# A change to a kernel

A Trainium2 kernel in raw Bass. Each change is traced through the code before it is run; then its result is given, and at the end why.

## The inputs

From the reference program:

~~~python
kernel_name = 'mk_audio_tower_d1_tok_aud1d512_r4_067c72'
~~~

The reference program's inputs, by name, type and shape:

~~~text
x: float32 [32, 40000]
L0_ffn_Wq: float32 [512, 128]
L0_ffn_bq: float32 [512]
L0_ffn_ln_g: float32 [64]
L0_ffn_ln_b: float32 [64]
L0_ffn_keys0: float32 [64, 32]
L0_ffn_keys1: float32 [64, 32]
L0_ffn_expert_down: float32 [4096, 128]
L0_ffn_expert_up: float32 [4096, 128]
~~~

## The kernel

This version passes the check below. Parts that the changes do not touch are left out, as marked.

~~~python
from contextlib import ExitStack
import numpy as np
import concourse.bass as bass
from concourse import mybir
F32 = mybir.dt.float32
BF16 = mybir.dt.bfloat16
I32 = mybir.dt.int32
U32 = mybir.dt.uint32
ALU = mybir.AluOpType
ACT = mybir.ActivationFunctionType
AX = mybir.AxisListType
D = 128
B, LEN = 32, 40000
NF = LEN // D + 1
TAIL = LEN - (NF - 1) * D
PAIRS = B // 2
PT = 2 * NF
NT = 5
START = [0, 128, 256, 384, PT - 128]
NTILES = PAIRS * NT
CH = [(0, 128), (128, 128), (256, NF - 256)]
H, QD, HALF, KEYS, TOP = 8, 64, 32, 64, 16
CAND = [(0, 1, 16, 0), (1, 1, 8, 16), (2, 2, 5, 24), (4, 4, 3, 34), (8, 8, 1, 46)]
NC = 54
NC8 = 38
FOLD = [(slice(34, 38), 0, 12), (slice(38, 42), 0, 8), (slice(42, 46), 0, 4), (slice(50, 54), 0, 4),
        (slice(46, 50), 1, 4), (slice(32, 34), 1, 12)]
NX, NY = 32, 4
NS = 4
NG, NQ = 4, 32
PICKED = -1000.0
SHIFT = 64.0
BASE = 768.0
RSQRT_MAGIC = float(0x5F3759DF)
RING = [0, 1, 0, 1, 2]
F_USES = [
# ... lines 37 to 39 left out
READ = {"VAR": ("stat_full", 1, 1), "ST0": ("stdT_full", 2, 1), "ST1": ("stdT_full", 2, 2)}
# ... lines 41 to 50 left out
def ring_use(k, t):
    return 2 * k + t // 2 if t < NT - 1 else k
def after(eng, sem, value):
    if isinstance(value, int) and value <= 0:
        return
    eng.wait_ge(sem, value)
def exists(k, t, lag):
    return not isinstance(k, int) or 0 <= NT * k + t - lag < NTILES
def build(nc, x, Wq, bq, ln_g, ln_b, keys0, keys1, down, up, ident_d, dct_d, indc_d, sel_d, row8_d, sel3_d, out):
    h2_dram = nc.dram_tensor("h2_scratch", [B * NF, D], F32).ap()
    out_rows = out.rearrange("b f d -> (b f) d")
    ctx = ExitStack()
    with ctx:
        def sb(name, shape, dt=F32):
            return ctx.enter_context(nc.sbuf_tensor(name, shape, dt))
        def pb(name, shape):
            return ctx.enter_context(nc.psum_tensor(name, shape, F32))
        def sem(name):
            return ctx.enter_context(nc.semaphore(name))
# ... lines 70 to 80 left out
        WK = sb("WK", [128, 1024])
        bKs = sb("bKs", [81, 1024], BF16)
        WB = sb("WB", [128, 16])
# ... lines 84 to 96 left out
        KB = sb("KB", [128, 256])
        DT = sb("DT", [128, 128])
# ... lines 99 to 104 left out
        E = sb("E", [128, 2, 3, NF])
# ... lines 106 to 158 left out
        bw = sb("bw", [128, 3, 3 * NY, 256], BF16)
        alpha = sb("alpha", [128, 3, 2, 128, NQ], BF16)
        WD = sb("WD", [128, 3, 3 * NY, NQ])
        ws = sb("ws", [128, NY, NQ])
        GL = sb("GL", [128, NY, NT, NQ])
        G = sb("G", [128, NY, NQ])
# ... lines 165 to 167 left out
        GLn = E[:, 0, :, :].rearrange("p c q -> p (c q)")[:, 0:NY * NT * NQ]
        spare = alpha[:, 0, :, :, :].rearrange("p a m q -> p (a m q)").bitcast(F32)
        wq_in = spare[:, 0:512].rearrange("p (c d) -> p c d", c=4)
        bqB = spare[:, 512:1024]
        gbq = spare[:, 1024:1536]
        kp = spare[0:64, 1536:2048].rearrange("p (c d) -> p c d", c=4)
        sel = spare[0:9, 2048:2560]
        row8 = spare[0:9, 2560:3072]
        bm1 = spare[0:9, 3072:3584]
        down_in = spare[:, 3584:3712]
        spare1 = alpha[:, 1, :, :, :].rearrange("p a m q -> p (a m q)").bitcast(F32)
        WgN = spare1[:, 0:512].rearrange("p (c d) -> p c d", c=4)
        BmT = spare1[:, 512:548].rearrange("p (c h) -> p c h", c=4)
        tmpb = spare1[:, 1024:1536]
        bkr = spare1[0:9, 1536:2560]
        sel3 = spare1[0:9, 2560:2803]
        WgT = spare1[:, 2880:3392]
        Bm = spare1[0:9, 3392:3904]
        gB = spare1[:, 3904:3968]
        bB = spare1[:, 3968:4032]
        spare2 = alpha[:, 2, :, :, :].rearrange("p a m q -> p (a m q)")
        bk = spare2[0:9, 0:3072].rearrange("p (j n) -> p j n", j=3)
        sel3b = spare2[0:9, 3072:3315].rearrange("p (j n) -> p j n", j=3)
        bsq = spare1[:, 2816:2880]
        SC = pb("SC", [128, 1024])
        U = pb("U", [128, 512])
        EB = pb("EB", [128, 512])
        STE = EB[:, 0:256]
        QB = [pb(f"QB{i}", [128, 512]) for i in range(2)]
        FO = QB[1][:, 384:512]
        FB = [pb(f"FB{i}", [128, 512]) for i in range(2)]
        names = """loaded zeroed wqT_full bmean_full wmean_full wcT_full bqc_in_full gbq_full bm_half bqT_full kss_part
            kseed_full knewton kn_full kbT_full dT_full weights_ready x_full xT_copied ss1_full sv1 seed1_full
            newton1 xn_full xnT_copied e_full rden_full h2c_full ss2_full sv2 seed2_full newton2 h2_full
            hid_full hidTn_full sq_full v3_full seed3_full newton3 std_full stdT_full hidT_full
            inner_full gelu_full gl_full hcs_full scores_full sraw_full eb_full
            rn_steps halves_full vs_full cs_full idxf_full ci_full c2_full zexp_full m_full wexp_full zs_full
            rz_full wz_full y_full st_full w1_full rest1_full w2_full rest2_full w3_full his_full lo_full
            beta_full alpha_full bw_full quads_full wd_full ws_steps g_full gd_full fo_full fin_full
            top_chain cand_chain identb_full wgn_psum wgn_full wk_psum wk_full bk_steps bks_psum bks_full
            wb_steps stat_full std_steps nrm_steps n2_steps seed4_full""".split()
        s = {n: sem(n) for n in names}
        h2_stored = [sem(f"h2_stored{b}") for b in range(2)]
        out_stored = [sem(f"out_stored{i}") for i in range(3)]
        res_full = [sem(f"res_full{i}") for i in range(3)]
        f_full = [sem("f0_full"), sem("f1_full")]
        def f_use(name):
            bank = 0 if name in F_USES[0] else 1
            return bank, F_USES[bank].index(name)
        def f_claim(eng, name, j):
            b, i = f_use(name)
            what, per, at = READ[F_USES[b][i - 1]]
            after(eng, s[what], per * (j if i else j - 1) + at)
            return FB[b]
        def f_wait(eng, name, j):
            b, i = f_use(name)
            eng.wait_ge(f_full[b], len(F_USES[b]) * j + i + 1)
            return FB[b]
# ... lines 226 to 235 left out
            def pair(k, fronts):
                for t in range(NT):
                    for p in range(4):
                        slot(k, t, p)
                        if fronts > 0:
                            front(k + 1, t, p)
                        if fronts > 1 and t == NT - 1 and p >= 2:
                            front(k + 2, -1, p)
# ... lines 244 to 250 left out
        def _(sp):
# ... lines 252 to 261 left out
            loads += [(upR[32 * g:32 * g + 32, :, :], up[0:128, :].rearrange("(x y) d -> x y d", y=NY))
                      for g in range(NG)]
            for dst, src in loads:
                sp.dma_start(dst, src).then_inc(s["loaded"], 16)
            def load_x(j):
                if isinstance(j, int) and j == 0:
                    sp.wait_ge(s["zeroed"], 1)
                else:
                    sp.wait_ge(f_full[1], len(F_USES[1]) * (j - 1) + 1)
                for b in range(2):
# ... lines 272 to 279 left out
            def front(j, t, p):
                if (t, p) == (2, 0):
                    if not isinstance(j, int) or j + 1 < PAIRS:
                        load_x(j + 1)
                if (t, p) in ((2, 1), (2, 2)):
                    b = p - 1
                    row = (2 * j + b) * NF
                    sp.wait_ge(s["h2_full"], 2 * j + b + 1)
                    sp.dma_start(h2_dram[bass.ds(row, 256), :].rearrange("(c p) d -> p c d", c=2),
                                 h2n[:, b, 0:2, :]).then_inc(h2_stored[b], 16)
                    sp.dma_start(h2_dram[bass.ds(row + 256, NF - 256), :],
                                 h2n[0:NF - 256, b, 2, :]).then_inc(h2_stored[b], 16)
            def slot(k, t, p):
                if p != 3:
                    return
                if exists(k, t, 5):
                    n = NT * k + t - 5
                    sp.wait_ge(s["fin_full"], n + 1)
                    row = PT * k + (START[t] - PT)
                    lead = 0 if t < NT - 1 else START[3] + 128 - START[4]
                    sp.dma_start(out_rows[bass.ds(row + lead, 128 - lead), :],
                                 ofin[lead:128, RING[t], :]).then_inc(out_stored[RING[t]], 16)
                if exists(k, t, 3):
                    n, tt = NT * k + t - 3, (t - 3) % NT
                    kk = k if t >= 3 else k - 1
                    after(sp, s["fin_full"], n - 1)
                    for b in range(2):
                        sp.wait_ge(h2_stored[b], 32 * kk + 32)
                    sp.dma_start(res[:, RING[tt], :], h2_dram[bass.ds(PT * kk + START[tt], 128), :]
                                 ).then_inc(res_full[RING[tt]], 16)
            load_x(0)
            drive(sp, slot, front, lambda t, p: None)
# ... lines 312 to 314 left out
        def _(pe):
            mm = nc.tensor.matmul
            def setup():
                pe.wait_ge(s["loaded"], 16 * 19)
                for c in range(4):
                    last = nc.tensor.transpose(U[:, 128 * c:128 * c + 128], wq_in[:, c, :], ident[:])
                last.then_inc(s["wqT_full"], 1)
                nc.tensor.transpose(QB[0][:, 0:128], down_in[:], ident[:]).then_inc(s["dT_full"], 1)
                pe.wait_ge(s["bqc_in_full"], 1)
                for c in range(4):
                    last = mm(QB[1][:, c:c + 1], bqB[0:1, 128 * c:128 * c + 128], ident[0:1, 0:1], start=True, stop=True)
                last.then_inc(s["bqT_full"], 1)
                pe.wait_ge(s["kn_full"], 4)
# ... lines 328 to 331 left out
            def transposes(name, j, src, rows_done):
                b = int(name[-1])
                bank = f_claim(pe, name, j)
                rows_done()
                for c, (st, n) in enumerate(CH):
                    last = nc.tensor.transpose(bank[:, st:st + n], src[0:n, b, c, 0:D], ident[0:n, 0:n])
                last.then_inc(f_full[f_use(name)[0]], 1)
            def front(j, t, p):
# ... lines 340 to 342 left out
                if (t, p) == (-1, 3):
                    for b in range(2):
                        bank = f_claim(pe, f"hc{b}", j)
                        pe.wait_ge(s["xT_copied"], 2 * j + b + 1)
                        for c, (st, n) in enumerate(CH):
                            last = mm(bank[0:n, 129 * c:129 * c + 129], xT[:, NF * b + st:NF * b + st + n], dct[:],
                                      start=True, stop=True)
                        last.then_inc(f_full[b], 1)
# ... lines 351 to 353 left out
                if (t, p) in ((0, 3), (1, 0)):
                    b = t
                    for c, (st, n) in enumerate(CH):
                        name = f"S{b}{c}"
                        bank = f_claim(pe, name, j)
                        pe.wait_ge(s["xnT_copied"], 2 * j + b + 1)
                        mm(bank[0:n, 0:NF], xnT[:, NF * b + st:NF * b + st + n], xnT[:, NF * b:NF * b + NF],
                           start=True, stop=True).then_inc(f_full[f_use(name)[0]], 1)
                if (t, p) == (1, 1):
                    for b in range(2):
                        bank = f_claim(pe, f"O{b}", j)
                        pe.wait_ge(s["e_full"], 6 * j + 3 * b + 3)
                        for c, (si, ni) in enumerate(CH):
                            for cj, (sj, nj) in enumerate(CH):
                                last = mm(bank[0:ni, 129 * c:129 * c + 129], E[0:nj, b, cj, si:si + ni],
                                          xns[0:nj, b, cj, :], start=(cj == 0), stop=(cj == 2))
                        last.then_inc(f_full[b], 1)
# ... lines 371 to 373 left out
                if (t, p) in ((2, 2), (3, 0)):
                    b = t - 2
                    for c in range(4):
                        bank = f_claim(pe, f"P{b}{c}", j)
                        pe.wait_ge(s["hidTn_full"], 2 * j + b + 1)
                        mm(bank[:, 0:NF], WcT[:, 128 * c:128 * c + 128], hidTn[:, NF * b:NF * b + NF],
                           start=True, stop=True).then_inc(f_full[c % 2], 1)
                if (t, p) == (3, 2):
# ... lines 382 to 384 left out
                    for tt in range(NT):
                        cols = slice(START[tt], START[tt] + 128)
                        for c in range(4):
                            mm(bank[:, 40 * tt:40 * tt + 24], sq[:, c, cols], indc[:, c, :], start=(c == 0), stop=(c == 3))
                        last = mm(bank[:, 40 * tt + 24:40 * tt + 40], hidTn[:, cols], WB[:], start=True, stop=True)
                    last.then_inc(f_full[0], 1)
                if (t, p) == (4, 0):
                    for name, tiles in (("ST0", range(4)), ("ST1", range(4, 5))):
                        bank = f_claim(pe, name, j)
                        pe.wait_ge(s["std_full"], j + 1)
                        for tt in tiles:
                            last = mm(bank[0:81, 128 * (tt % 4):128 * (tt % 4) + 128],
                                      stdin[:, tt, :, :, :].rearrange("p i j h -> p (i j h)"), identb[:],
                                      start=True, stop=True)
                        last.then_inc(f_full[f_use(name)[0]], 1)
            def inner(k):
                pe.wait_ge(s["sraw_full"], NT * k + NT)
                for y in range(NY):
                    at = 160 * y if y < 3 else 512
                    for g in range(NG):
                        w = DT[:, y:128:NY]
                        four = hidT[:, 0:512].rearrange("p (t q) -> p t q", t=4)[:, :, NQ * g:NQ * g + NQ]
                        mm(SC[32 * g:32 * g + 32, at:at + 128], w, four, start=True, stop=True)
                        last = mm(SC[32 * g:32 * g + 32, at + 128:at + 160], w,
                                  hidT[:, START[4] + NQ * g:START[4] + NQ * g + NQ], start=True, stop=True)
                last.then_inc(s["inner_full"], 1)
            def scores(k1, t1):
                pe.wait_ge(s["hidT_full"], k1 + 1)
                pe.wait_ge(s["stdT_full"], 2 * k1 + 2)
                after(pe, s["sraw_full"], NT * k1 + t1)
                after(pe, s["gelu_full"], k1)
                for half in range(2):
                    cols = slice(512 * half, 512 * half + 512)
                    mm(SC[:, cols], hidT[:, START[t1]:START[t1] + 128], WK[:, cols], start=True, stop=False)
                    last = mm(SC[:, cols], stdT[:, t1, :], bKs[:, cols], start=False, stop=True)
                last.then_inc(s["scores_full"], 1)
            def rows(src, eye, dst, end):
                for a in range(2):
                    last = mm(dst[:, 128 * a:128 * a + 128], src[:, 16 * a:16 * a + 16, :].rearrange("p c h -> p (c h)"),
                              eye[:], start=(a == 0), stop=False, skip_group_check=True)
                for i, (cells, a, row) in enumerate(FOLD):
                    w = H * (cells.stop - cells.start)
                    last = mm(dst[8 * row:8 * row + w, 128 * a:128 * a + 128],
                              src[:, cells, :].rearrange("p c h -> p (c h)"), eye[:], start=False,
                              stop=(end and i == len(FOLD) - 1), skip_group_check=True)
                return last
            def less(buf, i):
                return mm(U[:, 0:256], minusb[:], wp[:, buf, i, :], start=False, stop=(i == 1), skip_group_check=True)
            def slot(k, t, p):
                n = NT * k + t
                if p == 0 and t == NT - 1 and exists(k, 0, 0):
                    inner(k)
                if p == 1 and exists(k, t, -1):
                    k1, t1 = (k, t + 1) if t < NT - 1 else (k + 1, 0)
                    scores(k1, t1)
                if p == 1 and exists(k, t, 3):
                    pe.wait_ge(s["w1_full"], n - 2)
                    less(RING[(t - 3) % NT], 0).then_inc(s["rest1_full"], 1)
                if p == 2 and exists(k, t, 3):
                    pe.wait_ge(s["w2_full"], n - 2)
                    less(RING[(t - 3) % NT], 1).then_inc(s["rest2_full"], 1)
                if p == 3 and exists(k, t, 5):
                    after(pe, s["wd_full"], 4 * (n - 4) + 2 if exists(k, t, 4) else 4 * NTILES)
                    pe.wait_ge(s["gd_full"], n - 4)
                    pe.wait_ge(res_full[RING[t]], 16 * ring_use(k - 1, t) + 16)
                    for y in range(NY):
                        mm(FO, Gd[:, y, :], upR[:, y, :], start=(y == 0), stop=False)
                    mm(FO, ident[:], res[:, RING[t], :], start=False, stop=True).then_inc(s["fo_full"], 1)
                if exists(k, t, 4):
                    buf = RING[(t - 4) % NT]
                    if p == 0:
                        pe.wait_ge(s["alpha_full"], n - 3)
                        pe.wait_ge(s["bw_full"], n - 3)
                    bank = QB[p % 2]
                    after(pe, s["wd_full"], 4 * (n - 4) + p - 1)
                    bwv = bw[:, buf, :, :].rearrange("p s (a g q) -> p s a g q", a=2, g=NG)
                    for u in range(8):
                        for a in range(2):
                            last = mm(bank[:, 48 * u:48 * u + 48], alpha[:, buf, a, :, 8 * p + u],
                                      bwv[:, :, a, :, 8 * p + u], start=(a == 0), stop=(a == 1))
                    last.then_inc(s["quads_full"], 1)
                if p == 3 and exists(k, t, 2):
                    after(pe, s["lo_full"], n - 2)
                    pe.wait_ge(s["y_full"], n - 1)
                    rows(Ye, identb, STE, True).then_inc(s["eb_full"], 1)
                    after(pe, s["w3_full"], n - 2)
                    rows(Yw, ident, U[:, 0:256], False).then_inc(s["st_full"], 1)
            def late(t, p):
                if (t, p) == (-1, 2):
                    for c in range(4):
                        nc.tensor.transpose(U[:, 128 * c:128 * c + 128], WgT[:, 128 * c:128 * c + 128], ident[:])
                    for c in range(4):
                        last = nc.tensor.transpose(EB[:, 9 * c:9 * c + 9], Bm[:, 128 * c:128 * c + 128], ident[0:9, 0:9])
                    last.then_inc(s["wgn_psum"], 1)
                if (t, p) == (0, 2):
                    pe.wait_ge(s["wgn_full"], 1)
                    for c in range(4):
                        mm(SC[:, 256 * c:256 * c + 256], WgN[:, c, :], KB[:], start=True, stop=True)
                    for c in range(4):
                        last = mm(QB[c // 2][0:9, 256 * (c % 2):256 * (c % 2) + 256], BmT[:, c, :], KB[:],
                                  start=True, stop=True)
                    last.then_inc(s["wk_psum"], 1)
                if (t, p) == (1, 2):
                    pe.wait_ge(s["wk_full"], 1)
                    pe.wait_ge(s["bk_steps"], 8)
                    pe.wait_ge(s["identb_full"], 3)
                    for half in range(2):
                        for i in range(3):
                            last = mm(SC[0:81, 512 * half:512 * half + 512], sel3b[:, i, :],
                                      bk[:, i, 512 * half:512 * half + 512], start=(i == 0), stop=(i == 2))
                    last.then_inc(s["bks_psum"], 1)
                if (t, p) == (4, 3):
                    pe.wait_ge(s["bks_full"], 1)
# ... lines 498 to 500 left out
        def _(act):
            A = nc.scalar.activation
            def setup():
                act.wait_ge(s["kbT_full"], 1)
                A(KB[:], SC[:, 0:256], ACT.Copy).then_inc(s["weights_ready"], 1)
                act.wait_ge(s["dT_full"], 1)
                A(DT[:], QB[0][:, 0:128], ACT.Copy).then_inc(s["weights_ready"], 1)
                act.wait_ge(s["bqT_full"], 1)
                A(bqc[:], QB[1][:, 0:4], ACT.Copy).then_inc(s["weights_ready"], 1)
                A(identb[:], ident[:], ACT.Copy).then_inc(s["identb_full"], 1)
                A(minusb[:], ident[:], ACT.Copy, scale=-1.0).then_inc(s["identb_full"], 1)
                act.wait_ge(s["weights_ready"], 5)
                act.wait_ge(s["zeroed"], 2)
                A(sel3b[:].rearrange("p j n -> p (j n)"), sel3[:], ACT.Copy).then_inc(s["identb_full"], 1)
            def squares(dst, src, over, b, done):
                for c, (st, n) in enumerate(CH):
                    last = A(over[0:n, b, c, 0:D], src(c, n), ACT.Square, accum_out=dst[0:n, 3 * b + c:3 * b + c + 1])
                last.then_inc(done, 1)
                return last
            def front(j, t, p):
                if (t, p) == (-1, 3):
                    for b in range(2):
                        bank = f_wait(act, f"xT{b}", j)
                        A(xT[:, NF * b:NF * b + NF], bank[:, 0:NF], ACT.Copy).then_inc(s["xT_copied"], 1)
                if (t, p) == (-1, 3):
                    for b in range(2):
                        bank = f_wait(act, f"hc{b}", j)
                        squares(ss[0], lambda c, n: bank[0:n, 129 * c:129 * c + D], xns, b, s["ss1_full"])
                        after(act, s["h2c_full"], 2 * j + b - 1)
                        A(hcs[:, b, 0:2, :], bank[:, 0:258].rearrange("p (c d) -> p c d", c=2), ACT.Copy)
                        n = CH[2][1]
                        A(hcs[0:n, b, 2, :], bank[0:n, 258:387], ACT.Copy).then_inc(s["hcs_full"], 1)
                if (t, p) == (0, 2):
                    act.wait_ge(s["newton1"], 12 * j + 12)
                    act.wait_ge(s["hcs_full"], 2 * j + 2)
                    for b in range(2):
                        for c, (st, n) in enumerate(CH):
                            last = A(xns[0:n, b, c, 0:D], hcs[0:n, b, c, 0:D], ACT.Copy,
                                     scale=sy[0][0:n, 3 * b + c:3 * b + c + 1])
                        last.then_inc(s["xn_full"], 1)
                if (t, p) == (0, 3):
                    for b in range(2):
                        bank = f_wait(act, f"xnT{b}", j)
                        A(xnT[:, NF * b:NF * b + NF], bank[:, 0:NF], ACT.Copy).then_inc(s["xnT_copied"], 1)
                if (t, p) in ((0, 3), (1, 0)):
                    b = t
# ... lines 547 to 560 left out
                if (t, p) == (2, 1):
                    act.wait_ge(s["newton2"], 12 * j + 12)
                    for b in range(2):
                        for c, (st, n) in enumerate(CH):
                            last = A(hid[0:n, b, c, :], h2c[0:n, b, c, :], ACT.Copy,
                                     scale=sy[1][0:n, 3 * b + c:3 * b + c + 1])
                        last.then_inc(s["hid_full"], 1)
                if (t, p) == (2, 2):
                    for b in range(2):
                        bank = f_wait(act, f"hT{b}", j)
                        A(hidTn[:, NF * b:NF * b + NF], bank[:, 0:NF], ACT.Copy).then_inc(s["hidTn_full"], 1)
                if (t, p) in ((2, 2), (3, 0)):
                    b = t - 2
# ... lines 574 to 577 left out
                if (t, p) == (4, 0):
                    act.wait_ge(s["hidTn_full"], 2 * j + 2)
                    A(hidT[:], hidTn[:], ACT.Copy).then_inc(s["hidT_full"], 1)
                if (t, p) == (4, 0):
                    bank = f_wait(act, "ST0", j)
                    A(stdT[:, 0:4, :], bank[0:81, :].rearrange("p (t c) -> p t c", t=4), ACT.Copy).then_inc(s["stdT_full"], 1)
                    bank = f_wait(act, "ST1", j)
                    A(stdT[:, 4, :], bank[0:81, 0:128], ACT.Copy).then_inc(s["stdT_full"], 1)
            def slot(k, t, p):
                n = NT * k + t
# ... lines 588 to 593 left out
                if p == 0 and exists(k, t, 2):
                    buf = RING[(t - 2) % NT]
                    act.wait_ge(s["c2_full"], n - 1)
                    after(act, s["zs_full"], n - 2)
# ... lines 598 to 602 left out
                if p == 0 and exists(k, t, 3):
                    buf = RING[(t - 3) % NT]
                    act.wait_ge(s["st_full"], n - 2)
                    after(act, s["bw_full"], n - 4)
                    A(wp[:, buf, 0, :], U[:, 0:256], ACT.Copy).then_inc(s["w1_full"], 1)
                if p == 1 and exists(k, t, 5):
                    act.wait_ge(s["g_full"], n - 4)
                    for g in range(NG):
                        r = slice(32 * g, 32 * g + 32)
                        last = A(Gd[r, :, 32 * g:32 * g + 32], G[r, :, :], ACT.Copy)
                    last.then_inc(s["gd_full"], 1)
                if p == 0 and exists(k, t, 1):
                    buf = RING[(t - 1) % NT]
                    act.wait_ge(s["halves_full"], n)
                    after(act, s["ci_full"], n - 1)
                    A(idxf[:], idx[:, buf, :, :], ACT.Identity, bias=cquart[:]).then_inc(s["idxf_full"], 1)
                if p == 0 and t == NT - 1 and exists(k, 0, 0):
                    act.wait_ge(s["inner_full"], k + 1)
                    A(GLn[:, 0:480], SC[:, 0:480], ACT.Gelu)
                    A(GLn[:, 480:640], SC[:, 512:672], ACT.Gelu).then_inc(s["gelu_full"], 1)
                if p == 3 and t == NT - 1 and exists(k, 0, 0):
                    act.wait_ge(s["gelu_full"], k + 1)
                    after(act, s["g_full"], NT * k)
                    A(GL[:].rearrange("p y t q -> p (y t q)"), GLn, ACT.Copy).then_inc(s["gl_full"], 1)
                if p == 1 and exists(k, t, -1):
                    buf = RING[(t + 1) % NT]
                    act.wait_ge(s["scores_full"], n + 2)
                    after(act, s["halves_full"], n)
                    A(sraw[:, buf, :], SC[:], ACT.Copy).then_inc(s["sraw_full"], 1)
                if p == 1 and exists(k, t, 3):
                    act.wait_ge(s["rest1_full"], n - 2)
                    A(wp[:, RING[(t - 3) % NT], 1, :], U[:, 0:256], ACT.Copy).then_inc(s["w2_full"], 1)
                if p == 2 and exists(k, t, 3):
                    act.wait_ge(s["rest2_full"], n - 2)
                    A(wp[:, RING[(t - 3) % NT], 2, :], U[:, 0:256], ACT.Copy).then_inc(s["w3_full"], 1)
                if exists(k, t, 4):
                    act.wait_ge(s["quads_full"], 4 * (n - 4) + p + 1)
                if p == 3 and exists(k, t, 5):
                    buf = RING[t]
                    act.wait_ge(s["fo_full"], n - 4)
                    act.wait_ge(out_stored[buf], 16 * ring_use(k - 1, t) + 16)
                    A(ofin[:, buf, :], FO, ACT.Copy).then_inc(s["fin_full"], 1)
                if exists(k, t, 4):
                    if p == 0:
                        after(act, s["ws_steps"], 2 * (n - 5))
                    blocks = QB[p % 2][:, 0:384].rearrange("p (u s g) -> p s u g", u=8, g=NG)
                    for g in range(NG):
                        r = slice(32 * g, 32 * g + 32)
                        last = A(WD[r, RING[(t - 4) % NT], :, 8 * p:8 * p + 8], blocks[r, :, :, g], ACT.Copy)
                    last.then_inc(s["wd_full"], 1)
            def late(t, p):
                if (t, p) == (0, 0):
                    act.wait_ge(s["wgn_psum"], 1)
                    A(WgN[:].rearrange("p c d -> p (c d)"), U[:], ACT.Copy)
                    A(BmT[:].rearrange("p c h -> p (c h)"), EB[:, 0:36], ACT.Copy).then_inc(s["wgn_full"], 1)
                if (t, p) == (1, 0):
                    act.wait_ge(s["wk_psum"], 1)
                    A(WK[:], SC[:], ACT.Copy).then_inc(s["wk_full"], 1)
                if (t, p) == (2, 0):
                    act.wait_ge(s["bks_psum"], 1)
                    A(bKs[:], SC[0:81, :], ACT.Copy).then_inc(s["bks_full"], 1)
            setup()
            drive(act, slot, front, late)
        @block.gpsimd
        def _(pool):
            tt = nc.gpsimd.tensor_tensor
            def newton(y, xh, a, c, sem_, base, end=None):
                i = 0
                for r in range(3):
                    for o, p0, p1, op in ((a, y, y, ALU.mult), (a, a, xh, ALU.mult), (a, a, c, ALU.add), (end if end is not None and r == 2 else y, y, a, ALU.mult)):
                        if i:
                            pool.wait_ge(sem_, base + i)
                        tt(o, p0, p1, op).then_inc(sem_, 1)
                        i += 1
            def setup():
# ... lines 678 to 707 left out
                    def parts(i):
                        return stdin[:, :, i, :, 0:H]
                    def thrice(a):
                        return a.rearrange("p (t h) -> p t h", t=NT).unsqueeze(2).to_broadcast([128, NT, 3, H])
# ... lines 712 to 721 left out
                       ALU.subtract).then_inc(s["std_steps"], 1)
                    pool.wait_ge(s["std_steps"], 5 * j + 5)
                    tt(parts(2), thrice(sdr[:]), thrice(one[:]), ALU.mult).then_inc(s["std_full"], 1)
                    def halves(a):
                        return a.rearrange("p (n a) -> p n a", a=2)
                    def both(a):
                        return a.unsqueeze(2).to_broadcast([128, 40, 2])
                    tt(halves(nB[:]), halves(nB[:]), both(std[:]), ALU.mult).then_inc(s["nrm_steps"], 1)
                    tt(halves(nC[:]), both(v3[:]), C2[:].unsqueeze(1).to_broadcast([128, 40, 2]), ALU.mult
                       ).then_inc(s["nrm_steps"], 1)
                    pool.wait_ge(s["nrm_steps"], 4 * j + 2)
                    tt(nw[:], nA[:], nC[:], ALU.add).then_inc(s["nrm_steps"], 1)
                    pool.wait_ge(s["nrm_steps"], 4 * j + 3)
                    tt(n2[:], nw[:], nB[:], ALU.add).then_inc(s["nrm_steps"], 1)
            def cells(dst, v, done):
                halves = v.rearrange("p (h a) r -> p h a r", a=2)
                for i0, ni, nj, off in CAND:
                    by = "p h (j i) -> p h i j" if i0 == 4 else "p h (i j) -> p h i j"
                    o = dst[:, :, off:off + ni * nj].rearrange(by, i=ni)
                    a0 = halves[:, :, 0, i0:i0 + ni].unsqueeze(3).to_broadcast([128, H, ni, nj])
                    a1 = halves[:, :, 1, 0:nj].unsqueeze(2).to_broadcast([128, H, ni, nj])
                    last = tt(o, a0, a1, ALU.add)
                last.then_inc(done, 1)
            def slot(k, t, p):
                n = NT * k + t
                if p == 0 and exists(k, t, 5):
                    pool.wait_ge(s["wd_full"], 4 * (n - 4))
                    wd = WD[:, RING[t], :, :]
                    tt(ws[:], wd[:, 0:NY, :], wd[:, NY:2 * NY, :], ALU.add).then_inc(s["ws_steps"], 1)
                    pool.wait_ge(s["ws_steps"], 2 * (n - 5) + 1)
                    tt(ws[:], ws[:], wd[:, 2 * NY:3 * NY, :], ALU.add).then_inc(s["ws_steps"], 1)
                    pool.wait_ge(s["ws_steps"], 2 * (n - 5) + 2)
                    pool.wait_ge(s["gl_full"], k)
                    tt(G[:], ws[:], GL[:, :, t, :], ALU.mult).then_inc(s["g_full"], 1)
                if p == 0 and exists(k, t, 1):
                    buf = RING[(t - 1) % NT]
                    pool.wait_ge(s["halves_full"], n)
                    kk, t1 = (k, t - 1) if t else (k - 1, NT - 1)
                    pool.wait_ge(s["rn_steps"], 12 * kk + 12)
                    after(pool, s["cs_full"], n - 1)
                    tt(vs[:], vals[:, buf, :, :], rn[:, 16 * t1:16 * t1 + 16].unsqueeze(2).to_broadcast([128, 16, TOP]), ALU.mult
                       ).then_inc(s["vs_full"], 1)
                    pool.wait_ge(s["vs_full"], n)
                    after(pool, s["wexp_full"], n - 2)
                    cells(cs[:, buf, :, :], vs[:], s["cs_full"])
                if p == 0 and t == 0 and exists(k, t, 0):
                    pool.wait_ge(s["seed4_full"], k + 1)
                    newton(y4[:], xh4[:], na[:], c15[:], s["rn_steps"], 12 * k, rn[:])
                if p == 1 and exists(k, t, 1):
                    buf = RING[(t - 1) % NT]
                    if exists(k, t, 3):
                        pool.wait_ge(s["beta_full"], n - 2)
                    pool.wait_ge(s["idxf_full"], n)
                    cells(ci[:, buf, :, :], idxf[:], s["ci_full"])
                if p == 2 and exists(k, t, 2):
                    buf = RING[(t - 2) % NT]
                    pool.wait_ge(s["rz_full"], n - 1)
                    pool.wait_ge(s["wexp_full"], n - 1)
                    tt(wz[:], wexp[:], rz[:].unsqueeze(2).to_broadcast([128, H, NC]), ALU.mult).then_inc(s["wz_full"], 1)
                    pool.wait_ge(s["wz_full"], n - 1)
                    pool.wait_ge(s["m_full"], n - 1)
                    after(pool, s["st_full"], n - 2)
                    for Y, src in ((Yw, wz[:]), (Ye, ci[:, buf, :, :])):
                        last = tt(Y[:].rearrange("p c h -> p h c"), src, m[:], ALU.mult)
                    last.then_inc(s["y_full"], 1)
                if p == 3 and exists(k, t, 3):
                    buf = RING[(t - 3) % NT]
                    pool.wait_ge(s["w3_full"], n - 2)
                    pool.wait_ge(s["beta_full"], n - 2)
                    after(pool, s["quads_full"], 4 * (n - 4))
                    for i in range(3):
                        last = tt(bw[:, buf, NY * i:NY * i + NY, :], beta[:, buf, :, :],
                                  wp[:, buf, i, :].unsqueeze(1).to_broadcast([128, NY, 256]), ALU.mult)
                    last.then_inc(s["bw_full"], 1)
            setup()
            drive(pool, slot, front, lambda t, p: None)
        @block.vector
        def _(dve):
            V = nc.vector
            def seed(x_, xh, y, done):
                V.tensor_scalar(xh, x_, -0.5, None, ALU.mult)
                V.tensor_scalar(y.bitcast(I32), x_.bitcast(I32), -0.5, RSQRT_MAGIC, ALU.mult, ALU.add).then_inc(done, 1)
            def heads(ap, n=QD):
                return ap.rearrange("p (h q) -> p h q", q=n)
            def setup():
                dve.wait_ge(s["loaded"], 16 * 19)
                dve.wait_ge(s["zeroed"], 1)
                V.tensor_tensor(ksq[:], kin[:], kin[:], ALU.mult).then_inc(s["kss_part"], 1)
                dve.wait_ge(s["kss_part"], 1)
                V.tensor_reduce(kss[:], ksq[:], AX.X, ALU.add).then_inc(s["kss_part"], 1)
                dve.wait_ge(s["kss_part"], 2)
                V.tensor_scalar(kss[:], kss[:], 1e-24, None, ALU.max).then_inc(s["kss_part"], 1)
                dve.wait_ge(s["kss_part"], 3)
                seed(kss[:], kxh[:], ky[:], s["kseed_full"])
                V.tensor_reduce(bmean[:], heads(bqB[:]), AX.X, ALU.add).then_inc(s["bmean_full"], 1)
                dve.wait_ge(s["bmean_full"], 1)
# ... lines 818 to 844 left out
            def row_seed(i, j, done):
                dve.wait_ge((s["ss1_full"], s["ss2_full"])[i], 2 * j + 2)
                V.tensor_scalar(sv[i][:], ss[i][:], 1.0 / D, 1e-5, ALU.mult, ALU.add).then_inc((s["sv1"], s["sv2"])[i], 1)
                dve.wait_ge((s["sv1"], s["sv2"])[i], j + 1)
                seed(sv[i][:], sxh[i][:], sy[i][:], done)
# ... lines 850 to 877 left out
            def norms(j):
                dve.wait_ge(s["nrm_steps"], 4 * j + 4)
                after(dve, s["rn_steps"], 12 * j)
                V.scalar_tensor_tensor(out=n2[:], in0=nw[:], scalar=1e-7, in1=n2[:], op0=ALU.mult, op1=ALU.max
                                       ).then_inc(s["n2_steps"], 1)
                dve.wait_ge(s["n2_steps"], 2 * j + 1)
                V.scalar_tensor_tensor(out=n2[:].rearrange("p (n a) -> p n a", a=2),
                                       in0=v3[:].unsqueeze(2).to_broadcast([128, 40, 2]), scalar=1e-24,
                                       in1=n2[:].rearrange("p (n a) -> p n a", a=2), op0=ALU.mult, op1=ALU.max
                                       ).then_inc(s["n2_steps"], 1)
                dve.wait_ge(s["n2_steps"], 2 * j + 2)
                seed(n2[:], xh4[:], y4[:], s["seed4_full"])
            def slot(k, t, p):
# ... lines 891 to 896 left out
                if exists(k, t, 0) and p in (1, 2):
                    buf = RING[t]
                    chain = s["top_chain"]
                    raw = [sraw[:, buf, KEYS * i:KEYS * i + KEYS] for i in range(16)]
                    rest = [hrest[:, KEYS * i:KEYS * i + KEYS] for i in range(16)]
                    if p == 1:
                        for i in range(16):
                            V.max(vals[:, buf, i, 0:8], raw[i]).then_inc(chain, 1)
                        for i in range(16):
                            dve.wait_ge(chain, i + 1)
                            V.match_replace(rest[i], vals[:, buf, i, 0:8], raw[i], -1e30).then_inc(chain, 1)
                    else:
                        for i in range(16):
                            dve.wait_ge(chain, 16 + i + 1)
                            V.max(vals[:, buf, i, 8:16], rest[i]).then_inc(chain, 1)
                        for i in range(16):
                            V.max_index(idx[:, buf, i, 0:8], vals[:, buf, i, 0:8], raw[i]).then_inc(chain, 1)
                        for i in range(16):
                            dve.wait_ge(chain, 32 + i + 1)
                            last = V.max_index(idx[:, buf, i, 8:16], vals[:, buf, i, 8:16], rest[i])
                            last.then_inc(chain if i < 15 else s["halves_full"], 1)
                if p == 1:
                    digits, sums = exists(k, t, 3), exists(k, t, 2)
                    old = RING[(t - 3) % NT]
                    if digits:
                        dve.wait_ge(s["his_full"], n - 2)
                        V.scalar_tensor_tensor(out=lo[:], in0=STE, scalar=BASE, in1=hi[:, 0, :], op0=ALU.add, op1=ALU.subtract
                                               ).then_inc(s["lo_full"], 1)
                        after(dve, s["quads_full"], 4 * (n - 4))
                        h8 = hi[:].rearrange("p c (m q) -> p c m q", q=NQ)
                        a8 = alpha[:, old, :, :, :].rearrange("p a (g c x) q -> p c (a g) x q", g=NG, c=NS)
                        for xx in range(NX // NS):
                            last = V.tensor_scalar(a8[:, :, :, xx, :], h8, BASE + float(NY * xx), None, ALU.is_equal)
                        last.then_inc(s["alpha_full"], 1)
                    if digits:
                        after(dve, s["bw_full"], n - 4)
                        dve.wait_ge(s["lo_full"], n - 2)
                        for y in range(NY):
                            last = V.tensor_scalar(beta[:, old, y, :], lo[:], y - 1.5, None, ALU.is_equal)
                        last.then_inc(s["beta_full"], 1)
                    if t == NT - 1 and exists(k, t, -1):
                        norms(k + 1)
                    if sums:
                        dve.wait_ge(s["cand_chain"], 31)
                        dve.sem_clear(s["cand_chain"])
                        dve.wait_ge(s["zexp_full"], n - 1)
                        V.tensor_reduce(zs[:], zexp[:], AX.X, ALU.add).then_inc(s["zs_full"], 1)
                    if sums:
                        dve.wait_ge(s["zs_full"], n - 1)
                        after(dve, s["wz_full"], n - 2)
                        V.reciprocal(rz[:], zs[:]).then_inc(s["rz_full"], 1)
                if p == 3:
                    if exists(k, t, 1):
                        buf = RING[(t - 1) % NT]
                        dve.wait_ge(s["cs_full"], n)
                        after(dve, s["wexp_full"], n - 1)
# ... lines 953 to 962 left out
                        for h in range(H):
                            dve.wait_ge(chain, 2 * H + h + 1)
                            V.match_replace(c2[:, h, :], top[:, h, 8:16], crest[:, h, :], PICKED
                                            ).then_inc(chain if h < H - 1 else s["c2_full"], 1)
                    if exists(k, t, 0):
                        dve.wait_ge(s["top_chain"], 79)
                        dve.sem_clear(s["top_chain"])
            def late(t, p):
                if (t, p) == (0, 2):
                    step = s["wb_steps"]
                    V.tensor_tensor(heads(tmpb[:]), heads(WgT[:]), bB[:].unsqueeze(1).to_broadcast([128, H, QD]), ALU.mult
                                    ).then_inc(step, 1)
                    dve.wait_ge(step, 1)
                    V.tensor_reduce(WB[:], heads(tmpb[:], HALF), AX.X, ALU.add).then_inc(step, 1)
                    dve.wait_ge(step, 2)
                    V.tensor_scalar(WB[:], WB[:], 2.0, None, ALU.mult).then_inc(step, 1)
                    V.tensor_tensor(heads(tmpb[:]), heads(gbq[:]), bB[:].unsqueeze(1).to_broadcast([128, H, QD]), ALU.mult
                                    ).then_inc(step, 1)
                    dve.wait_ge(step, 4)
                    V.tensor_reduce(Bc2[:], heads(tmpb[:], HALF), AX.X, ALU.add).then_inc(step, 1)
                    dve.wait_ge(step, 5)
                    V.tensor_scalar(Bc2[:], Bc2[:], 2.0, None, ALU.mult)
                    V.tensor_tensor(bsq[:], bB[:], bB[:], ALU.mult).then_inc(step, 1)
                    dve.wait_ge(step, 6)
                    V.tensor_reduce(C2[:], heads(bsq[:], HALF), AX.X, ALU.add).then_inc(step, 1)
                    V.tensor_tensor(gsq[:], gcol[:], gcol[:], ALU.mult).then_inc(step, 1)
                    dve.wait_ge(step, 8)
                    V.tensor_scalar(indc[:, :, 8:24], indc[:, :, 8:24], gsq[:], None, ALU.mult).then_inc(step, 1)
                if (t, p) == (1, 0):
                    step = s["bk_steps"]
                    dve.wait_ge(s["wk_psum"], 1)
                    for half in range(2):
                        cols = slice(512 * half, 512 * half + 512)
                        src = QB[half][0:9, :]
                        V.tensor_copy(bk[:, 0, cols], src).then_inc(step, 1)
                        dve.wait_ge(step, 4 * half + 1)
                        V.tensor_tensor(bkr[:, cols], src, bk[:, 0, cols], ALU.subtract).then_inc(step, 1)
                        dve.wait_ge(step, 4 * half + 2)
                        V.tensor_copy(bk[:, 1, cols], bkr[:, cols]).then_inc(step, 1)
                        dve.wait_ge(step, 4 * half + 3)
                        V.tensor_tensor(bk[:, 2, cols], bkr[:, cols], bk[:, 1, cols], ALU.subtract).then_inc(step, 1)
# ... lines 1004 to 1030 left out
_INS = ["x", "L0_ffn_Wq", "L0_ffn_bq", "L0_ffn_ln_g", "L0_ffn_ln_b", "L0_ffn_keys0", "L0_ffn_keys1",
        "L0_ffn_expert_down", "L0_ffn_expert_up"]
def kernel(**inputs):
# ... lines 1034 to 1037 left out
    for name, a in [(n, inputs[n]) for n in _INS] + list(constants().items()):
        a = np.ascontiguousarray(a)
        arrays[f"in_{name}"] = a
        args.append(nc.dram_tensor(f"in_{name}", a.shape, mybir.dt.from_np(a.dtype), kind="ExternalInput").ap())
    out = nc.dram_tensor("out_0", (B, NF, D), F32, kind="ExternalOutput").ap()
# ... lines 1043 to 1046 left out
~~~

## The check

Each version is built for the chip and then run in the instruction-level simulator with its race detector on. The run must end, and the outputs must be finite and agree with the reference within bounds. A version can fail by a data race, a semaphore race, a deadlock, NaN or inf, wrong values, a read of memory that it has not written, or a refusal by the build. The simulator fills memory that was never written with NaN and refuses most reads of bytes that still belong to an earlier tile.

## Change 1, to the kernel above

~~~diff
--- before.py
+++ after.py
@@ -193,7 +193,8 @@
         U = pb("U", [128, 512])
         EB = pb("EB", [128, 512])
         STE = EB[:, 0:256]
-        QB = [pb(f"QB{i}", [128, 512]) for i in range(2)]
+        QBB = pb("QBB", [128, 1024])
+        QB = [QBB[:, 512 * i:512 * i + 512] for i in range(2)]
         FO = QB[1][:, 384:512]
         FB = [pb(f"FB{i}", [128, 512]) for i in range(2)]
         names = """loaded zeroed wqT_full bmean_full wmean_full wcT_full bqc_in_full gbq_full bm_half bqT_full kss_part
@@ -444,23 +445,23 @@
                     pe.wait_ge(s["w2_full"], n - 2)
                     less(RING[(t - 3) % NT], 1).then_inc(s["rest2_full"], 1)
                 if p == 3 and exists(k, t, 5):
-                    after(pe, s["wd_full"], 4 * (n - 4) + 2 if exists(k, t, 4) else 4 * NTILES)
+                    after(pe, s["wd_full"], 2 * (n - 4) + 2 if exists(k, t, 4) else 2 * NTILES)
                     pe.wait_ge(s["gd_full"], n - 4)
                     pe.wait_ge(res_full[RING[t]], 16 * ring_use(k - 1, t) + 16)
                     for y in range(NY):
                         mm(FO, Gd[:, y, :], upR[:, y, :], start=(y == 0), stop=False)
                     mm(FO, ident[:], res[:, RING[t], :], start=False, stop=True).then_inc(s["fo_full"], 1)
-                if exists(k, t, 4):
+                if p in (0, 2) and exists(k, t, 4):
                     buf = RING[(t - 4) % NT]
                     if p == 0:
                         pe.wait_ge(s["alpha_full"], n - 3)
                         pe.wait_ge(s["bw_full"], n - 3)
-                    bank = QB[p % 2]
-                    after(pe, s["wd_full"], 4 * (n - 4) + p - 1)
+                    after(pe, s["wd_full"], 2 * (n - 4) + p // 2)
                     bwv = bw[:, buf, :, :].rearrange("p s (a g q) -> p s a g q", a=2, g=NG)
-                    for u in range(8):
+                    for u in range(16):
+                        at = 512 * (u // 8) + 48 * (u % 8)
                         for a in range(2):
-                            last = mm(bank[:, 48 * u:48 * u + 48], alpha[:, buf, a, :, 8 * p + u],
+                            last = mm(QBB[:, at:at + 48], alpha[:, buf, a, :, 8 * p + u],
                                       bwv[:, :, a, :, 8 * p + u], start=(a == 0), stop=(a == 1))
                     last.then_inc(s["quads_full"], 1)
                 if p == 3 and exists(k, t, 2):
@@ -635,20 +636,22 @@
                 if p == 2 and exists(k, t, 3):
                     act.wait_ge(s["rest2_full"], n - 2)
                     A(wp[:, RING[(t - 3) % NT], 2, :], U[:, 0:256], ACT.Copy).then_inc(s["w3_full"], 1)
-                if exists(k, t, 4):
-                    act.wait_ge(s["quads_full"], 4 * (n - 4) + p + 1)
+                if p in (0, 2) and exists(k, t, 4):
+                    act.wait_ge(s["quads_full"], 2 * (n - 4) + p // 2 + 1)
                 if p == 3 and exists(k, t, 5):
                     buf = RING[t]
                     act.wait_ge(s["fo_full"], n - 4)
                     act.wait_ge(out_stored[buf], 16 * ring_use(k - 1, t) + 16)
                     A(ofin[:, buf, :], FO, ACT.Copy).then_inc(s["fin_full"], 1)
-                if exists(k, t, 4):
+                if p in (0, 2) and exists(k, t, 4):
                     if p == 0:
                         after(act, s["ws_steps"], 2 * (n - 5))
-                    blocks = QB[p % 2][:, 0:384].rearrange("p (u s g) -> p s u g", u=8, g=NG)
+                    blocks = QBB[:].rearrange("p (b c) -> p b c", b=2)[:, :, 0:384].rearrange(
+                        "p b (u s g) -> p s b u g", u=8, g=NG)
                     for g in range(NG):
                         r = slice(32 * g, 32 * g + 32)
-                        last = A(WD[r, RING[(t - 4) % NT], :, 8 * p:8 * p + 8], blocks[r, :, :, g], ACT.Copy)
+                        last = A(WD[r, RING[(t - 4) % NT], :, 8 * p:8 * p + 16].rearrange("p s (b u) -> p s b u", b=2),
+                                 blocks[r, :, :, :, g], ACT.Copy)
                     last.then_inc(s["wd_full"], 1)
             def late(t, p):
                 if (t, p) == (0, 0):
@@ -745,7 +748,7 @@
             def slot(k, t, p):
                 n = NT * k + t
                 if p == 0 and exists(k, t, 5):
-                    pool.wait_ge(s["wd_full"], 4 * (n - 4))
+                    pool.wait_ge(s["wd_full"], 2 * (n - 4))
                     wd = WD[:, RING[t], :, :]
                     tt(ws[:], wd[:, 0:NY, :], wd[:, NY:2 * NY, :], ALU.add).then_inc(s["ws_steps"], 1)
                     pool.wait_ge(s["ws_steps"], 2 * (n - 5) + 1)
@@ -788,7 +791,7 @@
                     buf = RING[(t - 3) % NT]
                     pool.wait_ge(s["w3_full"], n - 2)
                     pool.wait_ge(s["beta_full"], n - 2)
-                    after(pool, s["quads_full"], 4 * (n - 4))
+                    after(pool, s["quads_full"], 2 * (n - 4))
                     for i in range(3):
                         last = tt(bw[:, buf, NY * i:NY * i + NY, :], beta[:, buf, :, :],
                                   wp[:, buf, i, :].unsqueeze(1).to_broadcast([128, NY, 256]), ALU.mult)
@@ -922,7 +925,7 @@
                         dve.wait_ge(s["his_full"], n - 2)
                         V.scalar_tensor_tensor(out=lo[:], in0=STE, scalar=BASE, in1=hi[:, 0, :], op0=ALU.add, op1=ALU.subtract
                                                ).then_inc(s["lo_full"], 1)
-                        after(dve, s["quads_full"], 4 * (n - 4))
+                        after(dve, s["quads_full"], 2 * (n - 4))
                         h8 = hi[:].rearrange("p c (m q) -> p c m q", q=NQ)
                         a8 = alpha[:, old, :, :, :].rearrange("p a (g c x) q -> p c (a g) x q", g=NG, c=NS)
                         for xx in range(NX // NS):
~~~

### Trace

1. Hunks in the diff's order.
   - PSUM: `QB0` and `QB1` become halves of `QBB` [128, 1024]. `FO` stays columns 384:512 of the second half.
   - PE, FO group: its `wd_full` wait goes from `4 * (n - 4) + 2` to `2 * (n - 4) + 2`, and the tail value becomes `2 * NTILES`.
   - PE, quads: they run at p 0 and 2 only, 16 values of u each, into both halves. The wait is `2 * (n - 4) + p // 2`.
   - ACT: the `quads_full` wait and the `WD` copies run at p 0 and 2 only. Each copy takes 16 columns of u through a view with a bank dimension b.
   - Pool: the `wd_full` wait before `ws` and the `quads_full` wait before `bw` are rescaled to 2 per tile.
   - DVE: the `quads_full` wait before `alpha` is rescaled.

2. Does the PSUM layout still fit? SC is 2 banks, U 1, EB 1, QBB 2 and FB 2, so 8 of 8 banks as before. Each half of QBB is 512 fp32, one 2 KiB bank. A matmul lands at `at = 512 * (u // 8) + 48 * (u % 8)`. For u = 7 that is 336 to 384, and for u = 15 it is 848 to 896. No output crosses a bank, and none touches FO at 896 to 1024 of QBB.

3. Are all quad columns covered? `8 * p + u` runs 0 to 15 for p = 0 and 16 to 31 for p = 2. `WD[..., 8 * p:8 * p + 16]` takes 0:16 and then 16:32. The source view has strides s 4, b 512, u 48 at offset g, and the destination is s, b, u with b 8 apart. Both are [32, 12, 2, 8], so element (s, b, u) receives column 8p + 8b + u. The mapping is right. An ACT read over two banks already occurs in `A(WK[:], SC[:], ACT.Copy)`, and three free dimensions fit the 4-D operand form.

4. Do the counts agree? With m = n - 4 as the tile, each tile adds 2 to `quads_full` and 2 to `wd_full`.
   - First tile, n = 4, m = 0: quads p 0 wait for 0 (skipped) and p 2 wait for 1. ACT waits for 1 and 2.
   - n = 5: PE p 0 waits for `wd_full` 2 and p 2 for 3. Pool waits for `wd_full` 2, which is tile 0 complete.
   - Pool and DVE at n = 5 wait for `quads_full` 2, so tile 0 is consumed. The old value 4 meant the same.
   - Tail, n = NTILES + 4: FO waits for `2 * NTILES`, the final total. All counts are reachable.

5. Could the new order of PE and ACT deadlock? At p 0, PE issues quads after `alpha_full` and `bw_full` of n - 3, both produced in slot n - 1. ACT then copies, and PE at p 2 waits for that copy. At p 3, FO waits for 2(n - 4) + 2, which ACT gives at p 2 without needing FO. No cycle appears.

6. Is the FO matmul kept apart from the ACT copies out of the same bank? FO at slot n, p 3 waits for `wd_full` 2(n - 4) + 2, meaning both WD copies of tile n - 4 are finished. No ACT read of either QBB bank for quads is then in flight. That direction closes with the FO wait.

7. What of the other direction: the ACT read of FO against the next quads? In the old code QB[1] was written at p 1 and p 3.
   - At p 3 the old ACT first did `act.wait_ge(s["quads_full"], 4 * (n - 4) + p + 1)`, so PE's p 3 quads had finished before FO was read.
   - After the FO copy, ACT made the p 3 WD copy, bringing `wd_full` to 4(n - 3).
   - The next write of QB[1], at slot n + 1 p 1, waited for `4 * (n - 3) + 0`, that very increment. ACT is strict FIFO by the Trainium skill's tensor engine page, so the FO copy was behind it.
   
   In the new code ACT's last WD copy of slot n is at p 2, before the FO copy at p 3. Slot n + 1 p 0 now writes both banks, waiting for `2 * (n - 3)`, which the p 2 copy already reached. This wait no longer covers the FO copy.

8. Does another wait order them? Take k = 2, t = 1, n = 11. PE at p 3 issues FO with `fo_full` reaching 7. ACT then waits for `fo_full` 7 and `out_stored`, and copies FO from the second bank, incrementing `fin_full`. PE goes on as follows:
   - `rows`: waits for `lo_full` 9 (DVE, p 1), `y_full` 10 (Pool, p 2) and `w3_full` 9 (ACT, p 2). All precede the FO copy or do not depend on it.
   - `front(k + 1, 1, 3)`: the printed PE front has no branch for (1, 3). Three short spans of that front are left out. By their place they sit around (-1, ·), between (-1, 3) and (0, 3), and between (1, 1) and (2, 2).
   - Slot (2, 2, 0), n = 12: waits for `alpha_full` 9 (DVE, slot 11 p 1), `bw_full` 9 (Pool, slot 11 p 3) and `wd_full` 18 (ACT, slot 11 p 2).
   
   Pool's bw at slot 11 waits for `w3_full` 9, `beta_full` 9 and `quads_full` 14, and none of these follows the FO copy. No printed line of PE waits for `fin_full`; the sync engine does.

9. Do fronts hide it everywhere? At t = 0, PE's front (0, 3) waits for `xnT_copied`, issued by ACT after its slot p 3, so that boundary is ordered. At t = 4 with `fronts > 1`, the wait for `xT_copied` does the same. For t = 1, 2 and 3, and in trips without fronts, nothing printed does so.

10. Do the accesses conflict, though their columns differ? PE writes columns 0:384 of the bank for all partitions, in groups u 8 to 15, while ACT reads 384:512 of that bank on the same quadrants. The Trainium skill's PSUM page says that a TensorE write and a ScalarE read in one bank and quadrant collide even at disjoint columns, and that guards must go by bank. The race is therefore a PSUM bank conflict. FO's data is not overwritten, and start flags clear only bits after FO's group is complete, so wrong values by overwriting are not expected.

11. Weighing: coverage, counts, shapes and banks all hold. The remaining fault is the unordered pair of ACT's `A(ofin[:, buf, :], FO, ACT.Copy)` and the next slot's p 0 quads into the second half of QBB. It recurs at most tile boundaries. The forecast is that the race detector reports this bank conflict.

Verdict before the run: it fails with a data race (chance of passing: 7 in 100).

### Result

The version failed with a data race.

~~~text
PsumBankConflict: PSUM bank conflict (core 0): PE WRITE(QBB) and the earlier Activation READ(QBB) both use PSUM bank 5, partitions 0-31, and nothing orders them: the earlier instruction is Activation instruction #244 and engine PE is only synchronized with Activation instructions through #243.
Prior Instruction I-12555 : ACT Activation wait:S[out_stored1]>=16 out=[dt.float32@ofin_set+128:[[384, 128], [1, 128]]] in=[dt.float32@QBB_set+896:[[1024, 128], [1, 128]], 0, 1, 0] func=ActivationFunctionType.Copy  update:S[fin_full]++1
Current Instruction I-1597 :  PE Matmult out=[dt.float32@QBB_set+512:[[1024, 128], [1, 48]]] in=[dt.bfloat16@bw_set+3080:[[9216, 128], [256, 12], [32, 4]], dt.bfloat16@alpha_set+8200:[[24576, 128], [32, 128]]] start_tensor_calc=True stop_tensor_calc=False tile_size=(128, 128) tile_position=(0, 0) 
~~~

## Trying a fix

Steps 7, 8 and 10 found it: PE's p 0 quads write `QBB_set+512` in bank 5 while Activation #244, the `ofin` copy from `QBB_set+896`, is unordered; PE is synchronized only through #243. The copy's own `fin_full` increment must be waited for before those quads.

~~~diff
--- before.py
+++ after.py
@@ -455,4 +455,5 @@
                     buf = RING[(t - 4) % NT]
                     if p == 0:
+                        after(pe, s["fin_full"], n - 5)
                         pe.wait_ge(s["alpha_full"], n - 3)
                         pe.wait_ge(s["bw_full"], n - 3)
~~~

The FO copy of slot n - 1 raises `fin_full` to n - 5, so p 0 quads now follow it. It needs only PE's earlier FO group and older stores, so no cycle appears; the next increment follows PE's own p 3. The tail FO group, without quads, follows the previous copy through `gd_full`, raised later by ACT. A fault in left-out lines that this one hid remains the main risk, a small one. Chance of passing: 90 in 100.

The patched version passed the check.

The run confirms the added `fin_full` wait; the patched version was not run on a chip. It cures the fault, and gives up overlap of the `FO` copy with the u 0 to 7 quads, which write the first bank and needed no such wait. The forecast's "needs only PE's earlier FO group and older stores" is false: at t = 4, ACT's GL copy, with its `g_full` wait, comes first. No other printed place needs mending.

## Why change 1 failed

The deciding rule is in the Trainium skill's PSUM page: a TensorE write and a ScalarE read sharing a bank and quadrant collide even at disjoint columns. Before the change, ACT's p 3 `WD` copy, behind the `FO` copy in its queue, gave the count that PE waited for. A chip overlapping the two would raise `PSUM_COLLISION` and mostly read wrong data (not run).

The trace in hindsight. Steps 7 to 10 decided it, and the run of the patched version bears them out.

Step 8 is false in "`wd_full` 18 (ACT, slot 11 p 2)": at n = 12 the wait is 2 * 8 + 0 = 16, which slot 11, p 2 supplies. The argument stands with 16.

Step 8 is also false in "Three short spans of that front are left out": four are marked, lines 340 to 342, 351 to 353, 371 to 373 and 382 to 384, the last inside the (3, 2) branch.

Steps 8 and 9 rested partly on those lines; the message confirms that no wait there ordered slot 6 to slot 7. Their t = 0 exception agrees with a first report at t = 1.

To carry over. When two buffers share a PSUM bank and a change makes copies fewer or earlier, check that the semaphore guarding the next TensorE write still comes after every ScalarE or VectorE access to that bank in the same quadrant, disjoint columns included.
